# Layer-1 attention: edge counts kept as logarithms and added to the scores, with the DVE weighting pass removed and an ACT pass over each loaded count tile

A Trainium2 kernel in raw Bass, reviewed for correctness before it was run.

## The reference

~~~python
import numpy as np
import jax
import jax.numpy as jnp
def _softmax(x, axis=-1):
    return jax.nn.softmax(x, axis=axis)
def _gelu(x):
    return jax.nn.gelu(x, approximate=True)
def _silu(x):
    return jax.nn.silu(x)
def _sigmoid(x):
    return jax.nn.sigmoid(x)
def _layernorm(x, axis=-1, eps=1e-05):
    m = jnp.mean(x, axis=axis, keepdims=True)
    v = jnp.var(x, axis=axis, keepdims=True)
    return (x - m) / jnp.sqrt(v + eps)
def _scatter_add(tgt, idx, src, axis=0):
    return tgt.at[idx].add(src)
def _segment_sum(src, seg, n):
    return jax.ops.segment_sum(src, seg, n)
kernel_name = 'mk_gnn_preln_d2_gnn_r32_5f2463'
def setup_inputs(seed: int=0):
    np.random.seed(seed)
    _w = jnp.asarray
    def _rec_inputs():
        import jax
        import jax.numpy as jnp
        _gk = jax.random.key(seed)
        x = -0.0003713 + 1 * jax.random.normal(jax.random.fold_in(_gk, 1), (3125, 128), jnp.float32)
        _s = jax.random.randint(jax.random.fold_in(_gk, 2), (50000,), 0, 3125, jnp.int32)
        _d = jax.random.randint(jax.random.fold_in(_gk, 3), (50000,), 0, 3125, jnp.int32)
        _loop = jnp.arange(3125, dtype=jnp.int32)
        src = jnp.concatenate([_s, _d, _loop])
        dst = jnp.concatenate([_d, _s, _loop])
        _o = jnp.argsort(dst, stable=True)
        src = src[_o]
        dst = dst[_o]
        edge_weight = jax.random.uniform(jax.random.fold_in(_gk, 12), (103125,), jnp.float32, 0.0, 0.999999)
        return (x, src, dst, edge_weight)
    x, src, dst, edge_weight = _rec_inputs()
    def _L0_gnn_setup():
        import jax, jax.numpy as jnp
        import numpy as np
        N_NODES = 3125
        TAU = 1.0
        key = jax.random.key(seed)
        ks = jax.random.split(key, 7)
        in_c, out_c = (128, 128)
        E = 50000
        x = jax.random.normal(ks[0], (N_NODES, in_c), dtype=jnp.float32)
        edge_index = jax.random.randint(ks[1], (2, E), 0, N_NODES, dtype=jnp.int64)
        time_diffs = jax.random.uniform(ks[2], (E,), dtype=jnp.float32)
        sc = 1.0 / np.sqrt(in_c)
        W_S_w = jax.random.uniform(ks[3], (out_c, in_c), jnp.float32, -sc, sc)
        W_S_b = jax.random.uniform(ks[4], (out_c,), jnp.float32, -sc, sc)
        W_N_w = jax.random.uniform(ks[5], (out_c, in_c), jnp.float32, -sc, sc)
        W_N_b = jax.random.uniform(ks[6], (out_c,), jnp.float32, -sc, sc)
        return {'x': x, 'edge_index': edge_index, 'time_diffs': time_diffs, 'W_S_w': W_S_w, 'W_S_b': W_S_b, 'W_N_w': W_N_w, 'W_N_b': W_N_b}
    _L0_gnn_all = _L0_gnn_setup()
    _L0_gnn_in = {k: v for k, v in _L0_gnn_all.items() if k in ('W_S_w', 'W_S_b', 'W_N_w', 'W_N_b')}
    del _L0_gnn_all
    def _L1_gnn_setup():
        import jax, jax.numpy as jnp
        import numpy as np
        N, E, D_IN, D_OUT = (3125, 25000, 128, 128)
        key = jax.random.key(seed)
        ks = jax.random.split(key, 11)
        s = 1.0 / np.sqrt(D_IN)
        return {'x': jax.random.normal(ks[0], (N, D_IN), jnp.float32), 'edge_index': jax.random.randint(ks[1], (2, E), 0, N, jnp.int64), 'Wq': jax.random.normal(ks[2], (D_IN, D_OUT), jnp.float32) * s, 'bq': jax.random.normal(ks[3], (D_OUT,), jnp.float32) * 0.01, 'Wk': jax.random.normal(ks[4], (D_IN, D_OUT), jnp.float32) * s, 'bk': jax.random.normal(ks[5], (D_OUT,), jnp.float32) * 0.01, 'Wv': jax.random.normal(ks[6], (D_IN, D_OUT), jnp.float32) * s, 'bv': jax.random.normal(ks[7], (D_OUT,), jnp.float32) * 0.01, 'Ws': jax.random.normal(ks[8], (D_IN, D_OUT), jnp.float32) * s, 'bs': jax.random.normal(ks[9], (D_OUT,), jnp.float32) * 0.01}
    _L1_gnn_all = _L1_gnn_setup()
    _L1_gnn_in = {k: v for k, v in _L1_gnn_all.items() if k in ('Wq', 'bq', 'Wk', 'bk', 'Wv', 'bv', 'Ws', 'bs')}
    del _L1_gnn_all
    return {'x': x, 'src': src, 'dst': dst, 'edge_weight': edge_weight, 'L0_gnn_W_S_w': _L0_gnn_in['W_S_w'], 'L0_gnn_W_S_b': _L0_gnn_in['W_S_b'], 'L0_gnn_W_N_w': _L0_gnn_in['W_N_w'], 'L0_gnn_W_N_b': _L0_gnn_in['W_N_b'], 'L1_gnn_Wq': _L1_gnn_in['Wq'], 'L1_gnn_bq': _L1_gnn_in['bq'], 'L1_gnn_Wk': _L1_gnn_in['Wk'], 'L1_gnn_bk': _L1_gnn_in['bk'], 'L1_gnn_Wv': _L1_gnn_in['Wv'], 'L1_gnn_bv': _L1_gnn_in['bv'], 'L1_gnn_Ws': _L1_gnn_in['Ws'], 'L1_gnn_bs': _L1_gnn_in['bs']}
def reference(x, src, dst, edge_weight, L0_gnn_W_S_w, L0_gnn_W_S_b, L0_gnn_W_N_w, L0_gnn_W_N_b, L1_gnn_Wq, L1_gnn_bq, L1_gnn_Wk, L1_gnn_bk, L1_gnn_Wv, L1_gnn_bv, L1_gnn_Ws, L1_gnn_bs):
    import jax
    import jax.numpy as jnp
    def _L0_gnn_ref(x, edge_index, time_diffs, W_S_w, W_S_b, W_N_w, W_N_b):
        import jax, jax.numpy as jnp
        import numpy as np
        N_NODES = 3125
        TAU = 1.0
        row, col = (edge_index[0], edge_index[1])
        self_features = x @ W_S_w.T + W_S_b
        neighbor_features = x[col] @ W_N_w.T + W_N_b
        time_weights = jnp.exp(-time_diffs / TAU)[:, None]
        weighted = neighbor_features * time_weights
        aggregated = jax.ops.segment_sum(weighted, row, num_segments=N_NODES)
        return jax.nn.relu(self_features + aggregated)
    def _L1_gnn_ref(x, edge_index, Wq, bq, Wk, bk, Wv, bv, Ws, bs):
        import jax, jax.numpy as jnp
        import numpy as np
        N, E, D_IN, D_OUT = (3125, 25000, 128, 128)
        src, dst = (edge_index[0], edge_index[1])
        n = x.shape[0]
        d = Wq.shape[1]
        q = x @ Wq + bq
        k = x @ Wk + bk
        v = x @ Wv + bv
        scale = 1.0 / d ** 0.5
        logits = jnp.sum(q[dst] * k[src], axis=-1) * scale
        m = jax.ops.segment_max(logits, dst, num_segments=n)
        ex = jnp.exp(logits - m[dst])
        denom = jax.ops.segment_sum(ex, dst, num_segments=n)
        alpha = ex / denom[dst]
        agg = jax.ops.segment_sum(alpha[:, None] * v[src], dst, num_segments=n)
        out = agg + x @ Ws + bs
        return jax.nn.elu(out)
    edge_index = jnp.stack([src, dst])
    h = jnp.maximum(_layernorm(x, axis=-1), 0.0)
    x = x + _L0_gnn_ref(h, edge_index, edge_weight, L0_gnn_W_S_w, L0_gnn_W_S_b, L0_gnn_W_N_w, L0_gnn_W_N_b)
    h = jnp.maximum(_layernorm(x, axis=-1), 0.0)
    x = x + _L1_gnn_ref(h, edge_index, L1_gnn_Wq, L1_gnn_bq, L1_gnn_Wk, L1_gnn_bk, L1_gnn_Wv, L1_gnn_bv, L1_gnn_Ws, L1_gnn_bs)
    return x
_drawn_inputs = setup_inputs
def setup_inputs(seed=0):
    import zlib
    import numpy as np
    out = dict(_drawn_inputs(seed))
    spreads = {}
    factors = {'L0_gnn_W_S_b': 6.314,
     'L1_gnn_Wq': 8.0,
     'L1_gnn_bq': 200.0,
     'L1_gnn_Wk': 8.0,
     'L1_gnn_bk': 200.0,
     'L1_gnn_bv': 23.578,
     'L1_gnn_bs': 22.398}
    for name, (base, spread) in spreads.items():
        noise = np.random.default_rng([zlib.crc32(name.encode()), seed]).standard_normal(out[name].shape)
        drawn = base * np.exp(spread * noise) if base else spread * noise
        out[name] = jnp.asarray(drawn.astype(out[name].dtype))
    for name, factor in factors.items():
        out[name] = (out[name] * factor).astype(out[name].dtype)
    return out
~~~

## The kernel before

This version passed the check below.

Parts that the change does not touch are left out, as marked.

~~~python
from contextlib import ExitStack
import numpy as np
import concourse.bass as bass
from concourse import mybir
ALU = mybir.AluOpType
ACT = mybir.ActivationFunctionType
AX = mybir.AxisListType.X
F32 = mybir.dt.float32
BF16 = mybir.dt.bfloat16
I32 = mybir.dt.int32
P = 128
N = 3125
D = 128
E = 103125
NT = -(-N // P)
NP = NT * P
EPS = 1e-5
CHUNK = 256
NCH = -(-E // CHUNK)
EP = NCH * CHUNK
EC = EP // P
PAD_NODE = 1 << 20
TAIL = P
SLOTS = 64
WIN = SLOTS + 1
REC = 8
R_LO, R_HI, R_W = 2, 3, 4
QN = 32
NQ = NP // (2 * QN)
NB = -(-NQ // 4)
NW = 2 * NB
WG = [(0, 4), (4, 6), (10, 6), (16, 6), (22, 4)]
EARLY = 1
KEYS = 2 * NT
GP = 8
PW = 1024 // GP
TWO = 2
BLOCKS = 4
HOTS = BLOCKS + 1
NG = QN // GP
FIELDS = 5
F_KEY, F_LO, F_W = 0, 1, 2
assert sum(n for _, n in WG) == NW and all(n % 2 == 0 for _, n in WG)
assert EC * P == EP and NQ % 2 == 0 and 2 * KEYS <= PW and 2 * SLOTS == P
BIG = 2.0 ** 100
SMALL = 2.0 ** 60
PC = [(a, min(4, NT - a)) for a in range(0, NT, 4)]
NPC = len(PC)
SLOTS0 = 2 * NG
assert NPC < SLOTS0 and NPC % 2 == 1 and NT % 2 == 1
HC = 5
NC = NT // HC
CW = HC * P
assert NC * HC == NT
SG = [(0, 7), (7, 6), (13, 6), (19, 6)]
TOPS = 6
NSG = len(SG)
RING = 4
LOOP_FROM, LOOPS = 3, (NT - 4) // RING
LOOP_TO = LOOP_FROM + LOOPS * RING
STEPS = NT + 3
assert sum(n for _, n in SG) == NT and NSG % 2 == 0 and LOOP_TO < NT
TG = [(a, min(4, NT - a)) for a in range(0, NT, 4)]
FD = 640
NF = NP // FD
FH = FD // 2
def build_gnn(nc, x, dst, dst_next, dst_rows, samples, src, edge_weight, ids, consts, slow_iota,
              ws_t, wn_t, wq, wk, wv, wskip, b_s, b_n, bq, bk, bv, b_skip, out):
    outer = ExitStack()
    with outer:
        def sem(name):
            return outer.enter_context(nc.semaphore(name))
        def sb(stack, name, shape, dt=F32):
            return stack.enter_context(nc.sbuf_tensor(name, shape, dt))
        records = nc.dram_tensor("records", (EP + TAIL, REC), BF16).ap()
        gt = nc.dram_tensor("gt", (NT, P, NT, P), F32).ap()
        wt = nc.dram_tensor("wt", (NT, P, NT, P), F32).ap()
        bank = [outer.enter_context(nc.psum_tensor(f"bank{i}", [P, 2, 512], F32)) for i in range(4)]
        def ps(i):
            return bank[i // 2][:, i % 2, :]
        xs = sb(outer, "xs", [P, NT, D])
# ... lines 82 to 89 left out
        ident_b = sb(outer, "ident_b", [P, P], BF16)
        ones = sb(outer, "ones", [P, P])
        mean = sb(outer, "mean", [P, NT])
        rstd = sb(outer, "rstd", [P, NT])
        flag = sb(outer, "flag", [1, 1], I32)
        eps_col = sb(outer, "eps_col", [P, 1])
        WS_, WN_, WQ_, WK_, WV_, WX_ = range(6)
        kt3 = kT[:].rearrange("p (t f) -> p t f", t=NT)
        hT3 = hT[:].rearrange("p (t f) -> p t f", t=NT)
        qt3 = qT[:].rearrange("p (t f) -> p t f", t=NT)
        stage_end = sem("stage_end")
        s_samp, s_dst, s_src, s_w, s_const, s_x, s_wts = (
            sem(n) for n in ("s_samp", "s_dst", "s_src", "s_w", "s_const", "s_x", "s_wts"))
# ... lines 103 to 224 left out
        s4.close()
        s34.close()
        gl = [sem(f"gl{k}") for k in range(RING)]
        s_ready, masked, mx_ready, mt_ready, m_ready, dg_ready, mb_ready, mbc_ready = (
            sem(n) for n in ("s_ready", "masked", "mx_ready", "mt_ready", "m_ready", "dg_ready", "mb_ready", "mbc_ready"))
        topped = sem("topped")
        sub_done, exp_done, p_done, num_ready, rd_ready, pre_ready = (
            sem(n) for n in ("sub_done", "exp_done", "p_done", "num_ready", "rd_ready", "pre_ready"))
        pos_ready, pos_step, elu_exp, out_ready = (sem(n) for n in ("pos_ready", "pos_step", "elu_exp", "out_ready"))
        out_st = [sem("out_st0"), sem("out_st1")]
        block = outer.enter_context(nc.Block())
        def score_bank(g):
            return bank[g % 2][:].rearrange("p a b -> p (a b)")
        def live(t):
            return not isinstance(t, int) or 0 <= t < NT
        def xin_field(f):
# ... lines 241 to 246 left out
        def _(sp):
# ... lines 248 to 264 left out
            sp.wait_ge(s_recw, 1)
            sp.dma_start(records[0:EP, :].rearrange("(p c) f -> p c f", p=P), rec[:]).then_inc(s_recst, 16)
            sp.dma_start(records[EP:EP + TAIL, :], rpad[:].bitcast(BF16)).then_inc(s_recst, 16)
            sp.wait_ge(s_recst, 32)
            for s, n in ((groups, 2 * NG), (evacs, 4), (st[0], 16), (st[1], 16), (turned, NPC + 1), (l0_ev, 2),
                         (l0_mm, 2), (l0_add, NPC + 2), (masked, 2), (num_ready, RING), (mbc_ready, 1), (sub_done, 2 * NSG),
                         (p_done, RING * NSG), (pre_ready, 2), (out_ready, 2), (out_st[0], 16), (out_st[1], 16),
                         (fs_used, 1), (fs_ev, 4), (fs_free, 1)):
                sp.sem_inc(s, n)
            sp.wait_ge(s_flag, 1)
            slow = sp.value_load(flag[0:1, 0:1], min_val=0, max_val=1)
            end_stage(sp, 1)
            def load_w(t, v):
# ... lines 278 to 281 left out
            with sp.If(slow):
# ... lines 283 to 287 left out
                with sp.Fori(0, NF) as c:
                    with sp.Fori(0, NT) as h:
                        sp.wait_ge(fs_ev, (c * NT + h) * 4 + 8)
                        for table, k in ((gt, 0), (wt, 1)):
                            sp.dma_start(
                                table[bass.ds(c * fq, fq), :, bass.ds(h, 1), :].rearrange("b p h n -> p (b h) n"),
                                f_g[:, k, :].rearrange("p (b n) -> p b n", n=P)).then_inc(fs_st, 16)
                        sp.wait_ge(fs_st, (c * NT + h) * 32 + 32)
                        sp.sem_inc(fs_free, 1)
# ... lines 297 to 300 left out
            with sp.Else():
                def store_tile(i, v):
                    tile = sp.snap(i * 2 + v)
                    sp.wait_ge(evacs, 4 + (i * 2 + v + 1) * (4 * NG))
                    sp.dma_start(gt[bass.ds(tile, 1), :, :, :].rearrange("b p h n -> (b p) (h n)"),
                                 gst[:, v, :, :].rearrange("p h n -> p (h n)")).then_inc(st[v], 16)
# ... lines 307 to 309 left out
                store_tile(NT // 2, 0)
                sp.wait_ge(st[0], 16 + 16 * (NT // 2 + 1))
                sp.wait_ge(st[1], 16 + 16 * (NT // 2))
            end_stage(sp, 2)
            def load_g(t, v):
                tile = t if isinstance(t, int) else sp.snap(t)
                sp.wait_ge(p_done, (t + 1) * NSG)
                sp.dma_start(gl_sb[:, v, :], gt[bass.ds(tile, 1), :, :, :].rearrange("b p h n -> (b p) (h n)")).then_inc(gl[v], 16)
            for t in range(RING):
                load_g(t, t)
            end_stage(sp, 3)
            def store_rows(t, u):
                sp.wait_ge(out_ready, 2 + t + 1)
                if isinstance(t, int):
                    rows = min(P, N - t * P)
                    sp.dma_start(out[t * P:t * P + rows, :], res[0:rows, u, :]).then_inc(out_st[u], 16)
                else:
                    sp.dma_start(out[bass.ds(sp.snap(t * P), P), :], res[:, u, :]).then_inc(out_st[u], 16)
            load_g(RING, 0)
            with sp.Fori(0, (NT - 5) // RING) as i:
# ... lines 330 to 332 left out
            for t in range((NT - 5) // RING * RING, NT):
                store_rows(t, t % 2)
            sp.wait_ge(out_st[0], 16 + 16 * (-(-NT // 2)))
            sp.wait_ge(out_st[1], 16 + 16 * (NT // 2))
        @block.gpsimd
        def _(pool):
            pool.dma_start(samp_f[:], samples.to_broadcast([P, NCH])).then_inc(s_samp, 16)
            pool.memset(xs[:, NT - 1, :], 0.0).then_inc(s_x0, 1)
            pool.memset(ones[:], 1.0).then_inc(s_init, 1)
            pool.memset(rpad[:, 0:1], float(PAD_NODE)).then_inc(s_init, 1)
            pool.memset(rpad[:, 1:REC // 2], 0.0).then_inc(s_init, 1)
            pool.memset(rec32[:, :, 3], 0.0).then_inc(s_init, 1)
            pool.memset(eps_col[:], EPS).then_inc(s_init, 1)
            for g, (a, n) in enumerate(WG):
                pool.wait_ge(s_idx, g + 1)
                for k in range(a, a + n):
                    pool.indirect_dma_start(chunk[:, k, :], None, dst_rows,
                                            bass.IndirectOffsetOnAxis(first_i[:, k:k + 1], 0)).then_inc(s_chunk[g], 16)
            pool.wait_ge(s_recst, 32)
            for g, (a, n) in enumerate(WG):
# ... lines 353 to 361 left out
            for d in range(NC):
# ... lines 363 to 365 left out
                inv, shift = (ln_c[:, d % 2, r, :].unsqueeze(2).to_broadcast([P, HC, D]) for r in range(2))
                pool.tensor_tensor(xn[:, d % 2, :, :], xs[:, d * HC:(d + 1) * HC, :], inv, ALU.mult).then_inc(xn_scaled, 1)
                pool.wait_ge(xn_scaled, d + 1)
                pool.tensor_tensor(xn[:, d % 2, :, :], xn[:, d % 2, :, :], shift, ALU.add).then_inc(xn_ready, 1)
            end_stage(pool, 3)
            def subtract_max(t, v):
                pool.wait_ge(mbc_ready, 1 + t + 1)
                for a, n in SG:
                    part = sm[:, v, a * P:(a + n) * P].rearrange("p (h d) -> p h d", d=P)
                    pool.tensor_tensor(part, part, mbc[:, v % 2:v % 2 + 1, :].to_broadcast([P, n, P]),
                                       ALU.subtract).then_inc(sub_done, 1)
            def elu_rows(t, u, uses):
                pool.wait_ge(pos_ready, t + 1)
                pool.wait_ge(out_st[u], 16 * uses + 16)
                pool.tensor_tensor(res[:, u, :], pos[:, u, :],
                                   xs[:, bass.ds(t, 1), :].rearrange("p t f -> p (t f)"), ALU.add).then_inc(pos_step, 1)
                pool.wait_ge(pos_step, t + 1)
                pool.wait_ge(elu_exp, 3 * t + 3)
                pool.tensor_tensor(res[:, u, :], res[:, u, :], neg[:, u, :], ALU.add).then_inc(out_ready, 1)
            def pool_step(t, v, uses):
                if live(t - 1):
# ... lines 387 to 394 left out
            for t in range(LOOP_TO, STEPS):
                pool_step(t, t % RING, (t - 3) // 2)
        @block.scalar
        def _(act):
            act.wait_ge(s_w, 16)
            nc.scalar.activation(w_in[:], w_in[:], ACT.Exp, scale=-1.0).then_inc(s_ewx, 1)
            act.wait_ge(s_init, 5)
            act.wait_ge(s_dst, 32)
            nc.scalar.copy(rec32[:, :, 0], dst_i[:]).then_inc(s_rec, 1)
            act.wait_ge(s_split, 2)
            nc.scalar.copy(rec[:, :, R_LO], src_lo[:]).then_inc(s_rec, 1)
            nc.scalar.activation(rec[:, :, R_HI], src_hi[:], ACT.Identity, bias=1.0).then_inc(s_rec, 1)
            act.wait_ge(s_init, 5)
            act.wait_ge(s_x, 32)
            for t in range(NT):
                nc.scalar.activation(kt3[:, t, :], xs[:, t, :], ACT.Identity, accum_out=nmean[:, t:t + 1]).then_inc(s_sum, 1)
            act.wait_ge(s_ln, 1)
            for t in range(NT):
                nc.scalar.activation(qt3[:, t, :], xs[:, t, :], ACT.Square, bias=nmean[:, t:t + 1],
                                     accum_out=rstd[:, t:t + 1]).then_inc(s_sum, 1)
            act.wait_ge(s_sum, 2 * NT)
            nc.scalar.activation(rstd[:], rstd[:], ACT.Sqrt, bias=eps_col[:, 0:1], scale=1.0 / D).then_inc(s_std, 1)
            act.wait_ge(s_ln, 3)
            for n, (a, k) in enumerate(TG):
# ... lines 419 to 422 left out
            def copy_turned():
                for n, (a, k) in enumerate(TG):
                    act.wait_ge(s_tp, n + 1)
                    nc.scalar.copy(hT[:, a * P:(a + k) * P], ps(n % 2)[:, 0:k * P]).then_inc(s_hT, 1)
            copy_turned()
            act.wait_ge(s_const, 32)
# ... lines 429 to 439 left out
            for j, (a, k) in enumerate(PC):
                act.wait_ge(acc_mm, j + 1)
                nc.scalar.activation(kT[:, a * P:(a + k) * P], ps(6 + j % 2)[:, 0:k * P], ACT.Identity,
                                     bias=bcol[:, 0:1]).then_inc(acc_ev, 1)
            take_windows(WG[EARLY:])
            act.wait_ge(s_flag, 1)
# ... lines 446 to 450 left out
            def act_piece(s, w, j):
# ... lines 452 to 454 left out
                act.wait_ge(l0_mm, NPC * s + j + 1)
                nc.scalar.copy(wsb[:, at, 0:n], ps(4 + at)[:, 0:n]).then_inc(l0_ev, 1)
            with act.If(slow):
                act.wait_ge(fs_load, 64)
                nc.scalar.activation(f_w[:], f_w[:], ACT.Exp, scale=-1.0).then_inc(fs_exp, 1)
                with act.Fori(0, NF) as c:
                    with act.Fori(0, NT) as h:
                        act.wait_ge(fs_mm, c * NT + h + 1)
                        act.wait_ge(fs_free, c * NT + h + 1)
                        for a in range(2):
                            nc.scalar.activation(f_g[:, 0, a * FH:(a + 1) * FH], ps(a)[:, 0:FH], ACT.Identity,
                                                 bias=-SMALL, scale=BIG).then_inc(fs_ev, 1)
                            nc.scalar.copy(f_g[:, 1, a * FH:(a + 1) * FH], ps(2 + a)[:, 0:FH]).then_inc(fs_ev, 1)
                def act_turn(s, w):
                    act_hv(s, w)
                    for j in range(NPC):
                        act_piece(s, w, j)
                with act.Fori(0, NT // 2) as i:
# ... lines 473 to 475 left out
            with act.Else():
                def evacuate(t, v, uses, j):
# ... lines 478 to 480 left out
                        act.wait_ge(turned, NPC * t + 1)
                    act.wait_ge(groups, 2 * NG + t * SLOTS0 + j + 1)
                    cells = pair(g % 2).rearrange("p (j c) -> p j c", c=PW)
                    node = u * 2 * QN + g * 2 * GP
                    counts = cells[:, :, 0:KEYS].rearrange("p j (s h) -> p h j s", s=2)
                    place = gst[:, v, :, node:node + 2 * GP].rearrange("p h (j s) -> p h j s", s=2)
                    nc.scalar.activation(place, counts, ACT.Identity, bias=-SMALL, scale=BIG).then_inc(evacs, 1)
                    sums = wst[:, v, node * NT:(node + 2 * GP) * NT].rearrange("p (j c) -> p j c", c=KEYS)
                    nc.scalar.copy(sums, cells[:, :, KEYS:2 * KEYS]).then_inc(evacs, 1)
                def act_tile(t, v, uses, before):
                    for j in range(SLOTS0):
                        evacuate(t, v, uses, j)
                        if before and j == 0:
# ... lines 494 to 504 left out
            def root(d):
                act.wait_ge(ln_step, d * 3 + 3)
                nc.scalar.activation(ln_c[:, d % 2, 0, :], mv[:, :, 1], ACT.Sqrt, bias=eps_col[:, 0:1]).then_inc(ln_std, 1)
            root(0)
            root(1)
            act.wait_ge(s_qb, 1)
            for d in range(NC):
# ... lines 512 to 514 left out
                act.wait_ge(k_mm, d + 1)
                nc.scalar.activation(kT[:, cols], pair(2)[:, 0:CW], ACT.Identity, bias=bcol[:, 2:3]).then_inc(proj_a, 1)
                act.wait_ge(q_mm, d + 1)
                nc.scalar.activation(qT[:, cols], pair(2)[:, 0:CW], ACT.Identity, bias=bcol[:, 3:4],
                                     scale=float(D) ** -0.5).then_inc(proj_a, 1)
                if d + 2 < NC:
                    root(d + 2)
            end_stage(act, 3)
            def act_step(t, v):
                if live(t - 1):
                    w, s = (v - 1) % RING, t - 1
                    act.wait_ge(mb_ready, s + 1)
                    act.wait_ge(sub_done, s * NSG + NSG)
                    nc.scalar.copy(mbc[:, w % 2, :], ps(7)[:, 0:P]).then_inc(mbc_ready, 1)
                    for g, (a, n) in enumerate(SG):
                        act.wait_ge(sub_done, 2 * NSG + s * NSG + g + 1)
                        part = sm[:, w, a * P:(a + n) * P]
                        nc.scalar.activation(part, part, ACT.Exp).then_inc(exp_done, 1)
                if live(t - 3):
                    d, part = t - 3, neg[:, (v - 3) % 2, :]
                    act.wait_ge(pre_ready, 2 + d + 1)
                    act.wait_ge(out_ready, d + 1)
                    nc.scalar.activation(part, pre[:, (v - 3) % 2, :], ACT.Relu, scale=-1.0).then_inc(elu_exp, 1)
                    nc.scalar.activation(pos[:, (v - 3) % 2, :], pre[:, (v - 3) % 2, :], ACT.Relu).then_inc(pos_ready, 1)
                    act.wait_ge(elu_exp, 3 * d + 1)
                    nc.scalar.activation(part, part, ACT.Exp, scale=-1.0).then_inc(elu_exp, 1)
                    act.wait_ge(elu_exp, 3 * d + 2)
                    nc.scalar.activation(part, part, ACT.Identity, bias=-1.0).then_inc(elu_exp, 1)
            for t in range(LOOP_FROM):
                act_step(t, t % RING)
            with act.Fori(0, LOOPS) as i:
                for k in range(RING):
                    act_step(i * RING + LOOP_FROM + k, (LOOP_FROM + k) % RING)
            for t in range(LOOP_TO, STEPS):
                act_step(t, t % RING)
        @block.vector
        def _(dve):
            steps = [0]
            def step(ins):
                ins.then_inc(v_step, 1)
                steps[0] += 1
                dve.wait_ge(v_step, steps[0])
            V = nc.vector
            dve.wait_ge(s_samp, 16)
            dve.wait_ge(s_const, 32)
            for g, (a, n) in enumerate(WG):
                if g == 1:
                    dve.wait_ge(s_src, 16)
                    V.tensor_scalar(src_lo[:], src_i[:], P - 1, None, ALU.bitwise_and).then_inc(s_split, 1)
                    V.tensor_scalar(src_hi[:], src_i[:], 7, None, ALU.arith_shift_right).then_inc(s_split, 1)
                for k in range(a, a + n):
                    last = V.tensor_scalar(junk[:, k - a, 0:NCH], samp_f[:], nid[:, k:k + 1], 0.0, ALU.is_lt, ALU.add,
                                           accum_out=cnt[:, k:k + 1])
                    steps[0] += 1
                    last.then_inc(v_step, 1)
                dve.wait_ge(v_step, steps[0])
                step(V.tensor_scalar(first[:, a:a + n], cnt[:, a:a + n], -1.0, 0.0, ALU.add, ALU.max))
                V.tensor_copy(first_i[:, a:a + n], first[:, a:a + n]).then_inc(s_idx, 1)
            dve.wait_ge(s_sum, NT)
            V.tensor_scalar(nmean[:], nmean[:], -1.0 / D, None, ALU.mult).then_inc(s_ln, 1)
            dve.wait_ge(s_init, 5)
            dve.wait_ge(s_ewx, 1)
            step(V.tensor_copy(rec[:, :, R_W], w_in[:]))
            step(V.tensor_tensor(t_f[:], w_in[:], rec[:, :, R_W], ALU.subtract))
            step(V.tensor_copy(rec[:, :, R_W + 1], t_f[:]))
            step(V.tensor_tensor(t_f[:], t_f[:], rec[:, :, R_W + 1], ALU.subtract))
            V.tensor_copy(rec[:, :, R_W + 2], t_f[:]).then_inc(s_recw, 1)
            V.tensor_copy(ident[:], ctab[:, P:2 * P]).then_inc(s_id, 1)
            V.tensor_copy(ident_b[:], ctab[:, P:2 * P]).then_inc(s_id, 1)
            for g, (a, n) in enumerate(WG):
                if g == 1:
# ... lines 586 to 590 left out
                    dve.wait_ge(s_ln, 2)
                    V.tensor_tensor(nmean[:], nmean[:], mean[:], ALU.mult).then_inc(s_ln, 1)
                dve.wait_ge(s_chunk[g], 16 * n)
                for k in range(a, a + n):
# ... lines 595 to 602 left out
            def open_windows(g):
# ... lines 604 to 609 left out
                V.tensor_tensor(xin_field(F_KEY)[:, blocks], win_field(R_HI)[:, blocks],
                                valid[:].rearrange("p (b s) e -> p b s e", s=2)[:, blocks], ALU.mult).then_inc(s_xin, 1)
                for f, cell in ((F_LO, R_LO), (F_W, R_W), (F_W + 1, R_W + 1), (F_W + 2, R_W + 2)):
                    V.tensor_copy(xin_field(f)[:, blocks], win_field(cell)[:, blocks]).then_inc(s_xin, 1)
# ... lines 614 to 616 left out
            for n, (a, k) in enumerate(TG):
                dve.wait_ge(s_hn, n + 1)
                V.tensor_tensor(hv[:, a:a + k, 0:D], ps(2 + n % 2)[:, 0:k * D].rearrange("p (t f) -> p t f", f=D),
                                brow[:, 0:1, :].to_broadcast([P, k, D]), ALU.add).then_inc(s_hnev, 1)
            for g in range(EARLY, len(WG)):
                open_windows(g)
            dve.wait_ge(s_over, len(WG))
            step(V.tensor_reduce(bad[:, 1:2], over[:], AX, ALU.add))
            V.tensor_reduce(badsum[:], bad[:], AX, ALU.add).then_inc(s_bad, 1)
            dve.wait_ge(s_badsum, 1)
            V.tensor_scalar(flag[:], ps(6)[0:1, 0:1], 1.0, None, ALU.min).then_inc(s_flag, 1)
            dve.wait_ge(s_flag, 1)
            slow = dve.value_load(flag[0:1, 0:1], min_val=0, max_val=1)
            end_stage(dve, 1)
            def dve_piece(s, w, j):
# ... lines 632 to 635 left out
                cols = slice(a * P, (a + n) * P)
                V.tensor_tensor(kT[:, cols], kT[:, cols], ps(6 + at)[:, 0:n * P], ALU.add).then_inc(l0_add, 1)
            def tiles(d):
                return slice(d * HC, (d + 1) * HC)
            def rows_in(i):
                return pair(i)[:, 0:CW].rearrange("p (t f) -> p t f", f=D)
            def statistics(d):
                flat = xs[:, tiles(d), :].rearrange("p t f -> p (t f)")
                dve.wait_ge(r_turned, d + 1)
                V.scalar_tensor_tensor(out=flat, in0=pair(0)[:, 0:CW], scalar=0.0, in1=flat, op0=ALU.max,
                                       op1=ALU.add).then_inc(ln_step, 1)
                dve.wait_ge(ln_step, d * 3 + 1)
                for j in range(HC):
# ... lines 649 to 654 left out
            def inverse(d):
# ... lines 656 to 661 left out
                V.scalar_tensor_tensor(out=shift, in0=mv[:, :, 0], scalar=-1.0, in1=inv, op0=ALU.mult,
                                       op1=ALU.mult).then_inc(ln_done, 1)
            def dve_last_tile():
                for j in range(NPC):
# ... lines 666 to 668 left out
            with dve.If(slow):
# ... lines 670 to 675 left out
                def next_numbers(t, by):
                    V.tensor_scalar(t[:], t[:], float(by), None, ALU.add).then_inc(fs_num, 1)
                    dve.wait_ge(fs_num, 1)
                    dve.sem_clear(fs_num)
                with dve.Fori(0, NF):
                    with dve.Fori(0, NT):
                        with dve.Fori(0, EC) as t:
                            dve.wait_ge(fs_used, 1)
                            dve.sem_clear(fs_used)
                            V.tensor_scalar(f_oh[:], f_snum[:], f_src[:, bass.ds(t, 1)], None, ALU.is_equal).then_inc(fs_oh, 1)
                            V.tensor_scalar(f_od[:, 0, :], f_dnum[:], f_dst[:, bass.ds(t, 1)], None,
                                            ALU.is_equal).then_inc(fs_oh, 1)
                            V.tensor_scalar(f_od[:, 1, :], f_dnum[:], f_dst[:, bass.ds(t, 1)], f_w[:, bass.ds(t, 1)],
                                            ALU.is_equal, ALU.mult).then_inc(fs_oh, 1)
                        next_numbers(f_snum, P)
                    next_numbers(f_snum, -NP)
# ... lines 692 to 697 left out
            with dve.Else():
                def quad(t, u, pieces):
# ... lines 700 to 713 left out
                    for w in range(3):
                        V.tensor_tensor(block(1 + w), block(0), along(F_W + w, KEYS), ALU.mult).then_inc(onehot, 1)
                    for piece in pieces[1:]:
                        dve_piece(*piece)
                def dve_tile(t, v, before, two_before):
                    quad(t, 0, [(t - 2, v, j) for j in range(3, NPC)] if two_before else [])
                    quad(t, 1, [(t - 1, 1 - v, j) for j in range(3)] if before else [])
# ... lines 721 to 730 left out
            end_stage(dve, 2)
            V.tensor_scalar(bcol[:, 3:4], bcol[:, 1:2], float(D) ** -0.5, None, ALU.mult).then_inc(s_qb, 1)
            inverse(0)
            statistics(1)
            for d in range(NC):
# ... lines 736 to 740 left out
                V.tensor_tensor(vals[:, tiles(d), 0:D], rows_in(3), brow[:, 1:2, :].to_broadcast([P, HC, D]),
                                ALU.add).then_inc(proj_v, 1)
                dve.wait_ge(skip_mm, d + 1)
                V.tensor_tensor(hT3[:, tiles(d), :], rows_in(3), brow[:, 2:3, :].to_broadcast([P, HC, D]),
                                ALU.add).then_inc(proj_v, 1)
            end_stage(dve, 3)
            def mask(t, v, g):
                a, n = SG[g]
                dve.wait_ge(s_ready, t * NSG + g + 1)
                V.tensor_tensor(sm[:, v, a * P:(a + n) * P], score_bank(g)[:, 0:n * P],
                                gl_sb[:, v, a * P:(a + n) * P], ALU.min).then_inc(masked, 1)
            def weigh(t, v, g):
                a, n = SG[g]
                dve.wait_ge(exp_done, t * NSG + g + 1)
                part = sm[:, v, a * P:(a + n) * P]
                V.scalar_tensor_tensor(out=part, in0=gl_sb[:, v, a * P:(a + n) * P], scalar=0.0, in1=part,
                                       op0=ALU.max, op1=ALU.mult).then_inc(p_done, 1)
            def highest(t, v, k):
                def block(n, count=1):
                    return sm[:, v, n * P:(n + count) * P]
                def best(n, count=1):
                    return top[:, n * P:(n + count) * P]
                step, last = ((best(0, 6), block(0, 6), block(7, 6)), (best(0, 6), best(0, 6), block(13, 6)),
                              (best(0, 6), best(0, 6), block(19, 6)), (best(0, 3), best(0, 3), best(3, 3)),
                              (best(2), best(2), block(6)), (best(0), best(0), best(1)))[k], TOPS * t + k
                if k < 3:
                    dve.wait_ge(masked, 2 + t * NSG + k + 2)
                dve.wait_ge(topped, last)
                if k == 0:
                    dve.wait_ge(mx_ready, t)
                V.tensor_tensor(*step, ALU.max).then_inc(topped, 1)
            def dve_step(t, v, turn):
                now, before, two, three = live(t), live(t - 1), live(t - 2), live(t - 3)
                v2, u3 = (v - 2) % RING, (v - 3) % 2
                if now:
                    dve.wait_ge(gl[v], turn * 16 + 16)
                    dve.wait_ge(num_ready, t + 1)
                    mask(t, v, 0)
                if before:
                    dve.wait_ge(mt_ready, t)
                    V.tensor_reduce(mcol[:], ps(6)[:, 0:P], AX, ALU.max).then_inc(m_ready, 1)
                if two:
                    weigh(t - 2, v2, 0)
                if before:
                    dve.wait_ge(m_ready, t)
                    V.tensor_scalar(diag[:], ident[:], mcol[:, 0:1], None, ALU.mult).then_inc(dg_ready, 1)
                if three:
                    dve.wait_ge(num_ready, RING + t - 2)
                    V.tensor_scalar(rden[:, u3, :], ps(4 + u3)[:, D:D + 1], 1.0, None, ALU.max).then_inc(rd_ready, 1)
                if now:
                    mask(t, v, 1)
                if three:
                    dve.wait_ge(rd_ready, 2 * (t - 3) + 1)
                    V.reciprocal(rden[:, u3, :], rden[:, u3, :]).then_inc(rd_ready, 1)
                if two:
                    weigh(t - 2, v2, 1)
                if now:
                    highest(t, v, 0)
                    mask(t, v, 2)
                if three:
                    dve.wait_ge(rd_ready, 2 * (t - 3) + 2)
                    dve.wait_ge(out_ready, t - 3 + 1)
                    V.scalar_tensor_tensor(out=pre[:, u3, :], in0=ps(4 + u3)[:, 0:D], scalar=rden[:, u3, :],
                                           in1=hT[:, bass.ds((t - 3) * P, P)], op0=ALU.mult,
                                           op1=ALU.add).then_inc(pre_ready, 1)
                if two:
                    weigh(t - 2, v2, 2)
                if now:
                    highest(t, v, 1)
                    mask(t, v, 3)
                if two:
                    weigh(t - 2, v2, 3)
                if now:
                    for k in range(2, TOPS):
                        highest(t, v, k)
                    dve.wait_ge(topped, TOPS * t + TOPS)
                    V.tensor_tensor(mx[:], top[:, 0:P], top[:, 2 * P:3 * P], ALU.max).then_inc(mx_ready, 1)
            for t in range(LOOP_FROM):
                dve_step(t, t % RING, 0)
            with dve.Fori(0, LOOPS) as i:
                for k in range(RING):
                    dve_step(i * RING + LOOP_FROM + k, (LOOP_FROM + k) % RING, i + (LOOP_FROM + k) // RING)
            for t in range(LOOP_TO, STEPS):
                dve_step(t, t % RING, t // RING)
        @block.tensor
        def _(pe):
            T = nc.tensor
            pe.wait_ge(s_id, 2)
            for n, (a, k) in enumerate(TG):
                pe.wait_ge(s_xn, n + 1)
# ... lines 831 to 858 left out
                T.matmul(ps(6 + j % 2)[:, 0:k * P], wts[:, WS_, :], hT[:, a * P:(a + k) * P], start=True,
                         stop=True).then_inc(acc_mm, 1)
            for g in range(EARLY, len(WG)):
                turn_windows(g)
            pe.wait_ge(s_bad, 1)
            pe.wait_ge(acc_ev, NPC)
            pe.wait_ge(s_init, 5)
            T.matmul(ps(6)[0:1, 0:1], badsum[:], ones[:, 0:1], start=True, stop=True).then_inc(s_badsum, 1)
            pe.wait_ge(s_flag, 1)
            slow = pe.value_load(flag[0:1, 0:1], min_val=0, max_val=1)
            end_stage(pe, 1)
            def pe_turn(s, w, j, by_node):
                a, n = PC[j]
# ... lines 872 to 880 left out
            def pe_product(s, w, j):
# ... lines 882 to 886 left out
                pe.wait_ge(l0_add, NPC + NPC * s + j + 1)
                T.matmul(ps(6 + at)[:, 0:n], hvb[:, w, :], wsb[:, at, 0:n], start=True, stop=True).then_inc(l0_mm, 1)
            def turn_sums(d):
                if d >= 1:
# ... lines 891 to 899 left out
            with pe.If(slow):
                def edge_column(first, tiles_before=None):
                    pe.wait_ge(fs_oh, 3)
                    pe.sem_clear(fs_oh)
                    if first:
                        pe.wait_ge(fs_ev, tiles_before * 4 + 4)
                    for k in range(2):
                        for a in range(2):
# ... lines 908 to 929 left out
            with pe.Else():
                def pe_group(t, j):
                    u, g = j // NG, j % NG
                    if g == 0:
                        pe.wait_ge(onehot, (t * 2 + u + 1) * HOTS)
                    pe.wait_ge(evacs, (t * SLOTS0 + j) * 2 + 2)
                    for n in range(GP):
                        m, i = divmod(g * GP + n, TWO)
# ... lines 938 to 944 left out
                def pe_layer0(s, w, j):
                    if j == 0:
                        pe.wait_ge(evacs, 4 + (s + 1) * 2 * SLOTS0)
                    if j < NPC:
                        pe_turn(s, w, j, True)
                    if j >= 1:
                        pe_product(s, w, j - 1)
                def pe_tile(t, v, before):
                    for j in range(SLOTS0):
                        pe_group(t, j)
# ... lines 955 to 991 left out
            def scores(t, g):
                a, n = SG[g]
                pe.wait_ge(masked, t * NSG + g + 1)
                for j in range(n):
                    ins = T.matmul(score_bank(g)[:, j * P:(j + 1) * P], kT[:, (a + j) * P:(a + j + 1) * P],
                                   qT[:, bass.ds(t * P, P)], start=True, stop=True)
                ins.then_inc(s_ready, 1)
            def values(t, v, g):
                a, n = SG[g]
                pe.wait_ge(p_done, RING * NSG + t * NSG + g + 1)
                if g == 0:
                    pe.wait_ge(pre_ready, t + 1)
                for h in range(a, a + n):
                    ins = T.matmul(ps(4 + v % 2)[:, 0:D + 1], sm[:, v, h * P:(h + 1) * P], vals[:, h, :], start=h == 0,
                                   stop=h == NT - 1)
                if g == NSG - 1:
                    ins.then_inc(num_ready, 1)
            def pe_step(t, v):
                now, before, two = live(t), live(t - 1), live(t - 2)
                following = live(t + 1)
                if before:
                    pe.wait_ge(mx_ready, t)
                    T.transpose(ps(6)[:, 0:P], mx[:], ident[:]).then_inc(mt_ready, 1)
                if now:
                    scores(t, 2)
                if two:
                    values(t - 2, (v - 2) % RING, 0)
                if before:
                    pe.wait_ge(dg_ready, t)
                    pe.wait_ge(mbc_ready, t)
                    T.matmul(ps(7)[:, 0:P], ones[:], diag[:], start=True, stop=True).then_inc(mb_ready, 1)
                if now:
                    scores(t, 3)
# ... lines 1025 to 1045 left out
def kernel(x, src, dst, edge_weight, L0_gnn_W_S_w, L0_gnn_W_S_b, L0_gnn_W_N_w, L0_gnn_W_N_b, L1_gnn_Wq, L1_gnn_bq,
# ... lines 1047 to 1075 left out
    args = {k: nc.dram_tensor(f"in_{k}", v.shape, mybir.dt.from_np(v.dtype), kind="ExternalInput").ap()
            for k, v in arrays.items()}
    out = nc.dram_tensor("out_0", (N, D), F32, kind="ExternalOutput").ap()
# ... lines 1079 to 1082 left out
~~~

## The change

The kernel stores the logarithm of each edge count, so that the multiplicity enters the softmax as an added term in the exponent. The score mask becomes one addition, and the DVE `weigh` pass over every tile disappears. ACT prepares each loaded count tile one step ahead in `open_counts`, PE takes the exponentials directly on `exp_done`, and a ring slot is freed as soon as its tile has been masked. `LOWEST` bounds the column maximum so that columns without edges stay harmless.

~~~diff
--- before.py
+++ after.py
@@ -41,10 +41,11 @@
 FIELDS = 5
 F_KEY, F_LO, F_W = 0, 1, 2
 assert sum(n for _, n in WG) == NW and all(n % 2 == 0 for _, n in WG)
 assert EC * P == EP and NQ % 2 == 0 and 2 * KEYS <= PW and 2 * SLOTS == P
-BIG = 2.0 ** 100
-SMALL = 2.0 ** 60
+TINY = 2.0 ** -100
+STEEP = 2.0 ** 60
+LOWEST = -2.0 ** 50
 PC = [(a, min(4, NT - a)) for a in range(0, NT, 4)]
 NPC = len(PC)
 SLOTS0 = 2 * NG
 assert NPC < SLOTS0 and NPC % 2 == 1 and NT % 2 == 1
@@ -92,8 +93,9 @@
         mean = sb(outer, "mean", [P, NT])
         rstd = sb(outer, "rstd", [P, NT])
         flag = sb(outer, "flag", [1, 1], I32)
         eps_col = sb(outer, "eps_col", [P, 1])
+        tiny_col = sb(outer, "tiny_col", [P, 1])
         WS_, WN_, WQ_, WK_, WV_, WX_ = range(6)
         kt3 = kT[:].rearrange("p (t f) -> p t f", t=NT)
         hT3 = hT[:].rearrange("p (t f) -> p t f", t=NT)
         qt3 = qT[:].rearrange("p (t f) -> p t f", t=NT)
@@ -227,10 +229,10 @@
         gl = [sem(f"gl{k}") for k in range(RING)]
         s_ready, masked, mx_ready, mt_ready, m_ready, dg_ready, mb_ready, mbc_ready = (
             sem(n) for n in ("s_ready", "masked", "mx_ready", "mt_ready", "m_ready", "dg_ready", "mb_ready", "mbc_ready"))
         topped = sem("topped")
-        sub_done, exp_done, p_done, num_ready, rd_ready, pre_ready = (
-            sem(n) for n in ("sub_done", "exp_done", "p_done", "num_ready", "rd_ready", "pre_ready"))
+        sub_done, exp_done, opened, num_ready, rd_ready, pre_ready = (
+            sem(n) for n in ("sub_done", "exp_done", "opened", "num_ready", "rd_ready", "pre_ready"))
         pos_ready, pos_step, elu_exp, out_ready = (sem(n) for n in ("pos_ready", "pos_step", "elu_exp", "out_ready"))
         out_st = [sem("out_st0"), sem("out_st1")]
         block = outer.enter_context(nc.Block())
         def score_bank(g):
@@ -267,9 +269,9 @@
             sp.dma_start(records[EP:EP + TAIL, :], rpad[:].bitcast(BF16)).then_inc(s_recst, 16)
             sp.wait_ge(s_recst, 32)
             for s, n in ((groups, 2 * NG), (evacs, 4), (st[0], 16), (st[1], 16), (turned, NPC + 1), (l0_ev, 2),
                          (l0_mm, 2), (l0_add, NPC + 2), (masked, 2), (num_ready, RING), (mbc_ready, 1), (sub_done, 2 * NSG),
-                         (p_done, RING * NSG), (pre_ready, 2), (out_ready, 2), (out_st[0], 16), (out_st[1], 16),
+                         (pre_ready, 2), (out_ready, 2), (out_st[0], 16), (out_st[1], 16),
                          (fs_used, 1), (fs_ev, 4), (fs_free, 1)):
                 sp.sem_inc(s, n)
             sp.wait_ge(s_flag, 1)
             slow = sp.value_load(flag[0:1, 0:1], min_val=0, max_val=1)
@@ -312,9 +314,10 @@
                 sp.wait_ge(st[1], 16 + 16 * (NT // 2))
             end_stage(sp, 2)
             def load_g(t, v):
                 tile = t if isinstance(t, int) else sp.snap(t)
-                sp.wait_ge(p_done, (t + 1) * NSG)
+                if not isinstance(t, int) or t >= RING:
+                    sp.wait_ge(masked, 2 + (t - RING + 1) * NSG)
                 sp.dma_start(gl_sb[:, v, :], gt[bass.ds(tile, 1), :, :, :].rearrange("b p h n -> (b p) (h n)")).then_inc(gl[v], 16)
             for t in range(RING):
                 load_g(t, t)
             end_stage(sp, 3)
@@ -342,8 +345,9 @@
             pool.memset(rpad[:, 0:1], float(PAD_NODE)).then_inc(s_init, 1)
             pool.memset(rpad[:, 1:REC // 2], 0.0).then_inc(s_init, 1)
             pool.memset(rec32[:, :, 3], 0.0).then_inc(s_init, 1)
             pool.memset(eps_col[:], EPS).then_inc(s_init, 1)
+            pool.memset(tiny_col[:], TINY).then_inc(s_init, 1)
             for g, (a, n) in enumerate(WG):
                 pool.wait_ge(s_idx, g + 1)
                 for k in range(a, a + n):
                     pool.indirect_dma_start(chunk[:, k, :], None, dst_rows,
@@ -397,15 +401,15 @@
         @block.scalar
         def _(act):
             act.wait_ge(s_w, 16)
             nc.scalar.activation(w_in[:], w_in[:], ACT.Exp, scale=-1.0).then_inc(s_ewx, 1)
-            act.wait_ge(s_init, 5)
+            act.wait_ge(s_init, 6)
             act.wait_ge(s_dst, 32)
             nc.scalar.copy(rec32[:, :, 0], dst_i[:]).then_inc(s_rec, 1)
             act.wait_ge(s_split, 2)
             nc.scalar.copy(rec[:, :, R_LO], src_lo[:]).then_inc(s_rec, 1)
             nc.scalar.activation(rec[:, :, R_HI], src_hi[:], ACT.Identity, bias=1.0).then_inc(s_rec, 1)
-            act.wait_ge(s_init, 5)
+            act.wait_ge(s_init, 6)
             act.wait_ge(s_x, 32)
             for t in range(NT):
                 nc.scalar.activation(kt3[:, t, :], xs[:, t, :], ACT.Identity, accum_out=nmean[:, t:t + 1]).then_inc(s_sum, 1)
             act.wait_ge(s_ln, 1)
@@ -461,10 +465,10 @@
                     with act.Fori(0, NT) as h:
                         act.wait_ge(fs_mm, c * NT + h + 1)
                         act.wait_ge(fs_free, c * NT + h + 1)
                         for a in range(2):
-                            nc.scalar.activation(f_g[:, 0, a * FH:(a + 1) * FH], ps(a)[:, 0:FH], ACT.Identity,
-                                                 bias=-SMALL, scale=BIG).then_inc(fs_ev, 1)
+                            nc.scalar.activation(f_g[:, 0, a * FH:(a + 1) * FH], ps(a)[:, 0:FH], ACT.Ln,
+                                                 bias=tiny_col[:, 0:1]).then_inc(fs_ev, 1)
                             nc.scalar.copy(f_g[:, 1, a * FH:(a + 1) * FH], ps(2 + a)[:, 0:FH]).then_inc(fs_ev, 1)
                 def act_turn(s, w):
                     act_hv(s, w)
                     for j in range(NPC):
@@ -483,9 +487,9 @@
                     cells = pair(g % 2).rearrange("p (j c) -> p j c", c=PW)
                     node = u * 2 * QN + g * 2 * GP
                     counts = cells[:, :, 0:KEYS].rearrange("p j (s h) -> p h j s", s=2)
                     place = gst[:, v, :, node:node + 2 * GP].rearrange("p h (j s) -> p h j s", s=2)
-                    nc.scalar.activation(place, counts, ACT.Identity, bias=-SMALL, scale=BIG).then_inc(evacs, 1)
+                    nc.scalar.activation(place, counts, ACT.Ln, bias=tiny_col[:, 0:1]).then_inc(evacs, 1)
                     sums = wst[:, v, node * NT:(node + 2 * GP) * NT].rearrange("p (j c) -> p j c", c=KEYS)
                     nc.scalar.copy(sums, cells[:, :, KEYS:2 * KEYS]).then_inc(evacs, 1)
                 def act_tile(t, v, uses, before):
                     for j in range(SLOTS0):
@@ -519,9 +523,14 @@
                                      scale=float(D) ** -0.5).then_inc(proj_a, 1)
                 if d + 2 < NC:
                     root(d + 2)
             end_stage(act, 3)
-            def act_step(t, v):
+            def open_counts(t, v, turn):
+                act.wait_ge(gl[v], turn * 16 + 16)
+                nc.scalar.activation(gl_sb[:, v, :], gl_sb[:, v, :], ACT.Ln).then_inc(opened, 1)
+            def act_step(t, v, turn):
+                if live(t + 1):
+                    open_counts(t + 1, (v + 1) % RING, turn)
                 if live(t - 1):
                     w, s = (v - 1) % RING, t - 1
                     act.wait_ge(mb_ready, s + 1)
                     act.wait_ge(sub_done, s * NSG + NSG)
@@ -539,15 +548,16 @@
                     act.wait_ge(elu_exp, 3 * d + 1)
                     nc.scalar.activation(part, part, ACT.Exp, scale=-1.0).then_inc(elu_exp, 1)
                     act.wait_ge(elu_exp, 3 * d + 2)
                     nc.scalar.activation(part, part, ACT.Identity, bias=-1.0).then_inc(elu_exp, 1)
+            open_counts(0, 0, 0)
             for t in range(LOOP_FROM):
-                act_step(t, t % RING)
+                act_step(t, t % RING, (t + 1) // RING)
             with act.Fori(0, LOOPS) as i:
                 for k in range(RING):
-                    act_step(i * RING + LOOP_FROM + k, (LOOP_FROM + k) % RING)
+                    act_step(i * RING + LOOP_FROM + k, (LOOP_FROM + k) % RING, i + (LOOP_FROM + k + 1) // RING)
             for t in range(LOOP_TO, STEPS):
-                act_step(t, t % RING)
+                act_step(t, t % RING, (t + 1) // RING)
         @block.vector
         def _(dve):
             steps = [0]
             def step(ins):
@@ -571,9 +581,9 @@
                 step(V.tensor_scalar(first[:, a:a + n], cnt[:, a:a + n], -1.0, 0.0, ALU.add, ALU.max))
                 V.tensor_copy(first_i[:, a:a + n], first[:, a:a + n]).then_inc(s_idx, 1)
             dve.wait_ge(s_sum, NT)
             V.tensor_scalar(nmean[:], nmean[:], -1.0 / D, None, ALU.mult).then_inc(s_ln, 1)
-            dve.wait_ge(s_init, 5)
+            dve.wait_ge(s_init, 6)
             dve.wait_ge(s_ewx, 1)
             step(V.tensor_copy(rec[:, :, R_W], w_in[:]))
             step(V.tensor_tensor(t_f[:], w_in[:], rec[:, :, R_W], ALU.subtract))
             step(V.tensor_copy(rec[:, :, R_W + 1], t_f[:]))
@@ -747,15 +757,9 @@
             def mask(t, v, g):
                 a, n = SG[g]
                 dve.wait_ge(s_ready, t * NSG + g + 1)
                 V.tensor_tensor(sm[:, v, a * P:(a + n) * P], score_bank(g)[:, 0:n * P],
-                                gl_sb[:, v, a * P:(a + n) * P], ALU.min).then_inc(masked, 1)
-            def weigh(t, v, g):
-                a, n = SG[g]
-                dve.wait_ge(exp_done, t * NSG + g + 1)
-                part = sm[:, v, a * P:(a + n) * P]
-                V.scalar_tensor_tensor(out=part, in0=gl_sb[:, v, a * P:(a + n) * P], scalar=0.0, in1=part,
-                                       op0=ALU.max, op1=ALU.mult).then_inc(p_done, 1)
+                                gl_sb[:, v, a * P:(a + n) * P], ALU.add).then_inc(masked, 1)
             def highest(t, v, k):
                 def block(n, count=1):
                     return sm[:, v, n * P:(n + count) * P]
                 def best(n, count=1):
@@ -768,33 +772,29 @@
                 dve.wait_ge(topped, last)
                 if k == 0:
                     dve.wait_ge(mx_ready, t)
                 V.tensor_tensor(*step, ALU.max).then_inc(topped, 1)
-            def dve_step(t, v, turn):
-                now, before, two, three = live(t), live(t - 1), live(t - 2), live(t - 3)
-                v2, u3 = (v - 2) % RING, (v - 3) % 2
+            def dve_step(t, v):
+                now, before, three = live(t), live(t - 1), live(t - 3)
+                u3 = (v - 3) % 2
                 if now:
-                    dve.wait_ge(gl[v], turn * 16 + 16)
+                    dve.wait_ge(opened, t + 1)
                     dve.wait_ge(num_ready, t + 1)
                     mask(t, v, 0)
                 if before:
                     dve.wait_ge(mt_ready, t)
                     V.tensor_reduce(mcol[:], ps(6)[:, 0:P], AX, ALU.max).then_inc(m_ready, 1)
-                if two:
-                    weigh(t - 2, v2, 0)
                 if before:
                     dve.wait_ge(m_ready, t)
-                    V.tensor_scalar(diag[:], ident[:], mcol[:, 0:1], None, ALU.mult).then_inc(dg_ready, 1)
+                    V.tensor_scalar(diag[:], ident[:], mcol[:, 0:1], LOWEST, ALU.mult, ALU.max).then_inc(dg_ready, 1)
                 if three:
                     dve.wait_ge(num_ready, RING + t - 2)
                     V.tensor_scalar(rden[:, u3, :], ps(4 + u3)[:, D:D + 1], 1.0, None, ALU.max).then_inc(rd_ready, 1)
                 if now:
                     mask(t, v, 1)
                 if three:
                     dve.wait_ge(rd_ready, 2 * (t - 3) + 1)
                     V.reciprocal(rden[:, u3, :], rden[:, u3, :]).then_inc(rd_ready, 1)
-                if two:
-                    weigh(t - 2, v2, 1)
                 if now:
                     highest(t, v, 0)
                     mask(t, v, 2)
                 if three:
@@ -802,27 +802,23 @@
                     dve.wait_ge(out_ready, t - 3 + 1)
                     V.scalar_tensor_tensor(out=pre[:, u3, :], in0=ps(4 + u3)[:, 0:D], scalar=rden[:, u3, :],
                                            in1=hT[:, bass.ds((t - 3) * P, P)], op0=ALU.mult,
                                            op1=ALU.add).then_inc(pre_ready, 1)
-                if two:
-                    weigh(t - 2, v2, 2)
                 if now:
                     highest(t, v, 1)
                     mask(t, v, 3)
-                if two:
-                    weigh(t - 2, v2, 3)
                 if now:
                     for k in range(2, TOPS):
                         highest(t, v, k)
                     dve.wait_ge(topped, TOPS * t + TOPS)
                     V.tensor_tensor(mx[:], top[:, 0:P], top[:, 2 * P:3 * P], ALU.max).then_inc(mx_ready, 1)
             for t in range(LOOP_FROM):
-                dve_step(t, t % RING, 0)
+                dve_step(t, t % RING)
             with dve.Fori(0, LOOPS) as i:
                 for k in range(RING):
-                    dve_step(i * RING + LOOP_FROM + k, (LOOP_FROM + k) % RING, i + (LOOP_FROM + k) // RING)
+                    dve_step(i * RING + LOOP_FROM + k, (LOOP_FROM + k) % RING)
             for t in range(LOOP_TO, STEPS):
-                dve_step(t, t % RING, t // RING)
+                dve_step(t, t % RING)
         @block.tensor
         def _(pe):
             T = nc.tensor
             pe.wait_ge(s_id, 2)
@@ -861,9 +857,9 @@
             for g in range(EARLY, len(WG)):
                 turn_windows(g)
             pe.wait_ge(s_bad, 1)
             pe.wait_ge(acc_ev, NPC)
-            pe.wait_ge(s_init, 5)
+            pe.wait_ge(s_init, 6)
             T.matmul(ps(6)[0:1, 0:1], badsum[:], ones[:, 0:1], start=True, stop=True).then_inc(s_badsum, 1)
             pe.wait_ge(s_flag, 1)
             slow = pe.value_load(flag[0:1, 0:1], min_val=0, max_val=1)
             end_stage(pe, 1)
@@ -997,9 +993,9 @@
                                    qT[:, bass.ds(t * P, P)], start=True, stop=True)
                 ins.then_inc(s_ready, 1)
             def values(t, v, g):
                 a, n = SG[g]
-                pe.wait_ge(p_done, RING * NSG + t * NSG + g + 1)
+                pe.wait_ge(exp_done, t * NSG + g + 1)
                 if g == 0:
                     pe.wait_ge(pre_ready, t + 1)
                 for h in range(a, a + n):
                     ins = T.matmul(ps(4 + v % 2)[:, 0:D + 1], sm[:, v, h * P:(h + 1) * P], vals[:, h, :], start=h == 0,
~~~

## The check

The check is the build for the chip, then a run in the instruction-level simulator with its race detector on. The run must end, and the outputs must be finite and agree with the reference within bounds. The ways it can end:

A. it passes
B. a data race: two accesses to the same memory (SBUF, PSUM or DRAM) that nothing orders, a PSUM bank conflict among them
C. a semaphore race: a wait that different increments can meet, or an increment or clear that is not ordered with a wait and can change what the wait sees
D. deadlock or hang: instructions wait on each other for ever, whether the build finds the cycle, the simulator stops, or the run times out
E. NaN or inf turns up in an output or on the way
F. wrong values: finite, but they differ from the reference by more than the check allows
G. a read of memory that was never written or still holds another tile's data, or an access out of bounds
H. the build refuses the kernel: no space, an operand or instruction that the hardware rules do not allow, or a check of the builder such as low-precision accumulation
I. the chip stops the program with an error

## The review, before the run

**Values in the count table (highest risk).** Both writers of `gt` now store a logarithm. The fast path has `nc.scalar.activation(place, counts, ACT.Ln, bias=tiny_col[:, 0:1])`, and the slow path has the same with `f_g`. `TINY` is 2^-100, so count 0 is stored as -69.3, count 1 as ln(1 + 2^-100) = 0 in fp32, and count 2 as 0.693.

After the load, `open_counts` runs `nc.scalar.activation(gl_sb[:, v, :], gl_sb[:, v, :], ACT.Ln)` on those values, with neither scale nor bias. Count 0 becomes Ln(-69.3), which is NaN. Count 1 becomes Ln(0), which is -inf. Count 2 becomes -0.37.

A tile row spans 3200 columns and there are 103125 edges in about 10 million cells. Some 99 % of the cells have count 0, so nearly all of `gl_sb` is NaN from tile 0 on.

The pass was evidently meant to stretch the negative values and leave ln(count) alone. `STEEP = 2.0 ** 60` is defined and used by no changed line, and `LOWEST = -2.0 ** 50` only makes sense if empty cells lie far below it. A value of -69.3 alone would also be a weak mask, because scaled `Wq`, `Wk`, `bq` and `bk` give widely spread logits.

**Propagation.** `mask` adds NaN to the scores. Whatever `ALU.max` does with NaN, `sm` itself holds NaN through `subtract` and `Exp`. `values` then sums NaN over the source nodes of each output row. The clamp `max(..., 1.0)` covers only the denominator, so the numerator in `pre` stays NaN. Only a Relu that drops NaN would leave a finite, wrong output.

**gl_sb ring.** The DMA writes it, ACT rewrites it, and only `mask` reads it now. ACT waits on `gl[v]`, DVE waits `opened >= t + 1`, and the reload waits `masked >= 2 + (t - RING + 1) * NSG`. With the initial 2, that is all four masks of tile t-4. Safe.

**gl counts.** In the loop, step 4i+3+k opens tile 4i+4+k in slot k with turn i+1, which matches. The last is t=23, opening tile 24 in slot 0 and waiting for 6·16+16 = 112, against seven loads of 16. `live(t + 1)` stops it after that. `opened` reaches 25. Safe.

**sm.** DVE, Pool, ACT and PE touch it in turn. `values` waits `exp_done >= t * NSG + g + 1`, one increment per group from ACT alone. Reuse by tile t+4 is held by `num_ready`, starting at `RING`. Safe.

**Deadlock.** `act_step(s)` now blocks on tile s+1 before it serves tile s-1. SP preloads tiles 0 to 4, and the loop bounds imply that it pairs `store_rows(t)` with the load of t+5. Loading s+1 therefore needs at most the output of tile s-4. That output finishes with `act_step(s-1)` and DVE step s-1, neither of which needs `act_step(s)`. `masked` for tile s-3 also comes earlier. No cycle.

**s_init.** Pool now makes six increments, and the visible ACT, DVE and PE waits ask for 6. `tiny_col` is written long before the evacuations. Safe.

**PSUM.** `score_bank`, ps(4), ps(5), ps(6) and ps(7) keep their `masked`, `pre_ready`, `mt_ready` and `mbc_ready` guards. Removing `weigh` drops no edge that these relied on.

**DVE hazards.** `mcol` to `diag` still goes through `m_ready`, and `highest` through `masked` and `topped`. In `diag`, the off-diagonal zeros survive the maximum with `LOWEST`.

**Build.** `tiny_col` adds one fp32 column. `Ln` takes a [P, 1] bias, as `Sqrt` already does with `eps_col`. `BIG` and `SMALL` are gone, and every shown use of them was replaced. One in an omitted line is unlikely.

The place that deserves the least trust is the function in `open_counts`.

Chances: A 2 %, B 1 %, C 1 %, D 1 %, E 90 %, F 3 %, G 0.5 %, H 1 %, I 0.5 %.
Forecast: E.

## The result

The version produced NaN or inf.

~~~text
NonfiniteError: dt.float32@gl_sb_set:[[12800, 128], [1, 3200]]_acted has 405391 nan elements, 98.972412109375%
~~~

## Why

**The fault.** The logarithm of each edge count is taken twice. It is first taken when the table is written, in the fast path by `nc.scalar.activation(place, counts, ACT.Ln, bias=tiny_col[:, 0:1])`. The slow path writes the same thing into `f_g`. It is taken again after the load, by `nc.scalar.activation(gl_sb[:, v, :], gl_sb[:, v, :], ACT.Ln)`, with no scale and no bias.

**Arithmetic.** With `TINY = 2.0 ** -100`, a count of 0 is stored as about -69.3, a count of 1 as 0 and a count of 2 as about 0.693. The second `Ln` is therefore given -69.3 in every empty cell, and the logarithm of a negative number is NaN. It would give -inf for a count of 1 and about -0.37 for a count of 2.

**The message.** The pattern `[[12800, 128], [1, 3200]]` is one `gl_sb[:, v, :]`: 12800 is `RING` = 4 slots of 3200. It covers 128 × 3200 = 409600 elements. Of these, 405391 are NaN, which leaves 4209.

A tile of 128 nodes has on average 103125 × 128 / 3125 = 4224 edges, and a few of them share a cell. So 4209 is about the expected number of occupied cells. The NaN count is thus what the empty cells would give, and nothing suggests stale data or a race. The suffix `_acted` fits the output of an activation.

**Order of events.** `open_counts(0, 0, 0)` stands right after the definition of `act_step`, before the first call of it, and is ACT's first use of `gl_sb` in the lines shown. It waits for `gl[0]` to reach 16, then rewrites slot 0. The report names that operand, so the run stopped there, before `mask`, `Exp` or `values` could read the tile. The message prints no slot offset; tile 0 follows from code order.

**Repair.** No repair is shown. The second pass has to leave values of 0 and above alone and push negative ones far down. The diff defines `STEEP = 2.0 ** 60` and uses it nowhere, and omitted lines are unchanged, so they cannot use a name that is new. A leaky ReLU with `STEEP` as its negative slope fits. It gives -69.3 × 2^60, about -8e19, for an empty cell, and 0 and 0.693 for counts 1 and 2. `LOWEST = -2.0 ** 50` then lies far above an empty cell, so a column without edges gives exp of a huge negative number, which is 0.

With operations already in the code, the same map is `scalar_tensor_tensor` with `scalar=STEEP`, `op0=ALU.mult`, `op1=ALU.min` and the tile as both inputs. It belongs on DVE, with its own wait on `gl[v]` and the `opened` increment. Either form is not run. It would cure the cause, since empty cells would then be finite masks.

Merely turning the second `Ln` into a plain copy (the `opened` increment, on which DVE waits, has to stay) would remove these NaNs, but a mask of -69.3 may be too weak against logits from weights scaled by 8 on each side. Not run.

**Unrelated lines.** The moved waits (`masked` in `load_g`, `exp_done` in `values`), the sixth `s_init` increment, and the removal of `weigh` have no part in the message.

**Not settled.** The evidence does not show which function was meant, whether the fast or the slow path wrote the table, what the 4209 other elements held, or whether anything later in the new version is right.

## On a chip

Yes, by the code: the second `Ln` receives -69.3 in the empty cells and 0 where the count is 1, so the loaded entries are not the logarithms of the counts that the addition needs, and NaN or wrong output is to be expected. What the chip's `Ln` table returns for a negative input is shown nowhere, so NaN itself on silicon is not established. A repair that multiplies by `STEEP` adds a concern: a result for Ln(1) of only -1e-7 would become about -1e11 and mask the edge, and the Trainium skill ("ScalarE: Activation LUTs") says the results of table functions are not fp32-exact.

## The review in hindsight

The review was right, and the deciding step was to carry the three stored values through the second instruction: "Count 0 becomes Ln(-69.3), which is NaN." Its estimate that "Some 99 % of the cells have count 0" agrees with the 98.97 % reported. It also noticed that `STEEP` is defined and unused, which points at the missing function.

One part was not needed. It followed the NaN through `mask`, `Exp` and `values`, and kept some chance for F in case a Relu dropped it. The simulator reported the activation's own output, so nothing downstream mattered to the first failure.

The clearances of the `gl` counts, `sm` and the deadlock question are reasoned from code alone; the run stopped too early to test them.

## What to carry to other kernels

When a change moves a transformation into stored data, take the few values that the data can hold and carry each one through every writer and every reader, to see that it is applied once. Check the domain of a logarithm at its actual input, zero and negative values included, since the bias that protects one call does not protect another. A constant that a change defines and never uses can be a sign that some instruction lacks its intended operand or function. When a NaN report gives a count, compare it with the number of elements in the suspected class, here 405391 NaN elements against about 405400 empty cells expected among 409600.
